# A change to a kernel

A Trainium2 kernel in raw Bass. Each change is traced through the code before it is run; then its result is given, and at the end why.

## The inputs

From the reference program:

~~~python
kernel_name = 'mk_adaln_d1_jaxref_r8_846b46'
_drawn_inputs = setup_inputs
def setup_inputs(seed: int=0):
    np.random.seed(seed)
    _w = jnp.asarray
    def _L0_attn_setup():
        import jax, jax.numpy as jnp
        import numpy as np
        N_FILTERS = 128
        N_HEADS = 16
        key = jax.random.key(seed)
        k1, k2, k3 = jax.random.split(key, 3)
        x = jax.random.normal(k1, (8, 128, N_FILTERS), dtype=jnp.float32)
        w_qkv = jax.random.normal(k2, (N_FILTERS, N_FILTERS * 3), dtype=jnp.float32) * (0.02 / N_FILTERS) ** 0.5
        w_out = jax.random.normal(k3, (N_FILTERS, N_FILTERS), dtype=jnp.float32) * (0.02 / N_FILTERS) ** 0.5
        return {'x': x, 'w_qkv': w_qkv, 'w_out': w_out}
    _L0_attn_in = _L0_attn_setup()
    def _L0_ffn_setup():
        import jax, jax.numpy as jnp
        import numpy as np
        TOP_K = 2
        EPS = 1e-20
        def _moe(x, w_router, w_gate, w_up, w_down):
            B, S, D = x.shape
            E = w_router.shape[1]
            xf = x.reshape(-1, D)
            T = xf.shape[0]
            scores = jax.nn.softmax(xf @ w_router, axis=-1)
            topk_w, topk_idx = jax.lax.top_k(scores, TOP_K)
            topk_w = topk_w / (jnp.sum(topk_w, axis=-1, keepdims=True) + EPS)
            comb = jnp.zeros((T, E), dtype=xf.dtype).at[jnp.arange(T)[:, None], topk_idx].set(topk_w)
            g = jnp.einsum('td,edh->eth', xf, w_gate)
            u = jnp.einsum('td,edh->eth', xf, w_up)
            h = jax.nn.silu(g) * u
            out_e = jnp.einsum('eth,ehd->etd', h, w_down)
            y = jnp.einsum('etd,te->td', out_e, comb)
            return y.reshape(B, S, D)
        key = jax.random.key(seed)
        ks = jax.random.split(key, 5)
        B, S, D, E, H = (2, 256, 128, 8, 176)
        sd = 1.0 / np.sqrt(D)
        sh = 1.0 / np.sqrt(H)
        return {'x': jax.random.normal(ks[0], (B, S, D), dtype=jnp.float32), 'w_router': jax.random.normal(ks[1], (D, E), dtype=jnp.float32) * sd, 'w_gate': jax.random.normal(ks[2], (E, D, H), dtype=jnp.float32) * sd, 'w_up': jax.random.normal(ks[3], (E, D, H), dtype=jnp.float32) * sd, 'w_down': jax.random.normal(ks[4], (E, H, D), dtype=jnp.float32) * sh}
    _L0_ffn_in = _L0_ffn_setup()
    _L0_c = _w((lambda *s: np.random.randn(*s).astype(np.float32) * 0.05)(8, 128))
    _L0_wmod = _w((lambda *s: np.random.randn(*s).astype(np.float32) * 0.05)(128, 6 * 128) * 128 ** (-0.5))
    _d = {'L0_attn_x': _L0_attn_in['x'], 'L0_attn_w_qkv': _L0_attn_in['w_qkv'], 'L0_attn_w_out': _L0_attn_in['w_out'], 'L0_ffn_w_router': _L0_ffn_in['w_router'], 'L0_ffn_w_gate': _L0_ffn_in['w_gate'], 'L0_ffn_w_up': _L0_ffn_in['w_up'], 'L0_ffn_w_down': _L0_ffn_in['w_down'], 'L0_c': _L0_c, 'L0_wmod': _L0_wmod}
    _x0 = _d['L0_attn_x']
    _d['L0_attn_x'] = jax.random.normal(jax.random.fold_in(jax.random.key(seed), 1), (8, 512, 128), dtype=_x0.dtype)
    del _x0
    return _d
def setup_inputs(seed=0):
    import zlib
    import numpy as np
    out = dict(_drawn_inputs(seed))
    spreads = {}
    factors = {'L0_attn_w_qkv': 22.25, 'L0_attn_w_out': 22.821}
    for name, (base, spread) in spreads.items():
        noise = np.random.default_rng([zlib.crc32(name.encode()), seed]).standard_normal(out[name].shape)
        drawn = base * np.exp(spread * noise) if base else spread * noise
        out[name] = jnp.asarray(drawn.astype(out[name].dtype))
    for name, factor in factors.items():
        out[name] = (out[name] * factor).astype(out[name].dtype)
    return out
~~~

## The kernel

This version passes the check below. Parts that the changes do not touch are left out, as marked.

~~~python
from contextlib import ExitStack
import concourse.bass as bass
from concourse import mybir
F32 = mybir.dt.float32
F32R = mybir.dt.float32r
BF16 = mybir.dt.bfloat16
ALU = mybir.AluOpType
ACT = mybir.ActivationFunctionType
AX = mybir.AxisListType
def adaln_block(nc, x, w_qkv, w_out, w_router, w_gate, w_up, w_down, c, wmod, out):
    B, N, C = x.shape
    E, _, HID = w_gate.shape
    H = 16
    DH = C // H
    P = 128
    CH = N // P
    G = 4
    NG = H // G
    SLOTS = NG * CH
    AHEAD = 8
    DRAIN = SLOTS - AHEAD
    NEXT_BLOCK = 4
    BACK = 5
    LAG = 3
    HIDDEN = 4
    PAIRS = H // 2
    SCORES = 3
    NJ = wmod.shape[1] // C
    SA, CA, GA, SB, CB, GB = range(NJ)
    KT = E * HID // P
    KQ = 6 * DH
    KM = KQ + 3
    KS = P // 2
    VW = 32
    SHARE = 2
    ROOM = VW // SHARE
    NO = NG // SHARE
    OCH = CH // NO
    INV_SCALE = float(C) ** -0.5
    LN_EPS, TOPK_EPS, GATE_MIN = 1e-5, 1e-20, 0.25
    Q_HIGH, Q_MID, Q_LOW = 0, 1, 2
    K_LOW, K_HIGH, K_MID = 0, 1, 2
    STORES = 2 * 3
    LOADS = 2
    def schedule(b):
        plan = {(0, 2): ("max1", b), (4, 2): ("max2", b), (8, 2): ("max3", b), (12, 1): ("max0", b + 1),
                (3, 0): ("o0", b - 1), (4, 0): ("o1", b - 1), (5, 0): ("attnT", b - 1), (6, 0): ("proj", b - 1),
                (8, 0): ("v", b + 1), (10, 0): ("x1T", b - 1), (11, 0): ("router", b - 1), (14, 0): ("xT", b + 2),
                (15, 0): ("combT", b - 1)}
        if b == 0:
            plan.update({(0, 0): ("xT", 1), (1, 0): ("q", 1), (2, 0): ("k", 1)})
        else:
            plan.update({(1, 0): ("q", b + 1), (2, 0): ("k", b + 1)})
        return {at: task for at, task in sorted(plan.items()) if 0 <= task[1] < B}
    PROJECT = ("xT", "q", "k", "v")
    OUTPUT = ("o0", "o1", "attnT", "proj", "x1T", "router", "combT")
    BEFORE = PROJECT + ("max0",)
    TURNS = [(b, at) for b in range(B) for at in schedule(b)]
    def misc_use(b, at):
        return len(BEFORE) + TURNS.index((b, at))
    def tail_use(n):
        return len(BEFORE) + len(TURNS) + n
    TAIL = OUTPUT
    TAIL_AT = {(0, 1): "o0", (1, 0): "o1", (2, 1): "attnT", (3, 0): "proj",
               (6, 1): "x1T", (7, 1): "router", (10, 1): "combT"}
    UNITS = SLOTS * G
    TURN = {"row": G * (1 + AHEAD) + 2, "col": G * 1 + 2}
    def score_bank(kind, u):
        return (u + (SCORES - UNITS % SCORES) * (u >= TURN[kind])) % SCORES
    def score_distance(kind, u):
        return next(d for d in range(1, 2 * SCORES) if score_bank(kind, (u - d) % UNITS) == score_bank(kind, u))
    EXPERT_ROWS = [[(e, max(0, e * HID - P * k), min(P, (e + 1) * HID - P * k))
                    for e in range(E) if e * HID < P * (k + 1) and (e + 1) * HID > P * k] for k in range(KT)]
    def ring_distance(k):
        if k >= HIDDEN:
            return HIDDEN
        return k + KT - max(j for j in range(KT) if j % HIDDEN == k)
    ctx = ExitStack()
    with ctx:
        def sb(name, shape, dt=F32):
            return ctx.enter_context(nc.sbuf_tensor(name, shape, dt))
        def sem(name):
            return ctx.enter_context(nc.semaphore(name))
        def dram(name, shape, dt):
            return nc.dram_tensor(name, shape, dt, kind="Internal").ap()
        q_scr = dram("q_scr", (2, KS, PAIRS, N), BF16)
        k_scr = dram("k_scr", (2, KS, PAIRS, N), BF16)
        max_scr = dram("max_scr", (G * 3 * CH, P), BF16)
        h2T_scr = dram("h2T_scr", (B, C, N), F32)
        combT_scr = dram("combT_scr", (B, E, N), F32)
        wqkv_sb = sb("wqkv_sb", [C, 3 * C])
        wqk_sb = sb("wqk_sb", [C, 2, C])
        wo_sb = sb("wo_sb", [C, C])
        wr_sb = sb("wr_sb", [C, E])
        wmod_sb = sb("wmod_sb", [C, NJ * C])
        c_sb = sb("c_sb", [B, C])
        c_act = sb("c_act", [B, C])
        unused = sb("unused", [B, C])
        cT = sb("cT", [C, B])
        mod = sb("mod", [C, NJ, B])
        mod_tmp = sb("mod_tmp", [C, 2, 2, B])
        ga_rows = sb("ga_rows", [P, B, C])
        ident = sb("ident", [P, P])
        ident16 = sb("ident16", [P, P], BF16)
        neg_half = sb("neg_half", [P, (B - 1) * CH])
        w_raw = sb("w_raw", [P, E * HID])
        wg_hi, wg_lo, wu_hi, wu_lo, wd_hi, wd_lo = (
            sb(n, [P, KT, C], F32R) for n in ("wg_hi", "wg_lo", "wu_hi", "wu_lo", "wd_hi", "wd_lo"))
        bn1 = sb("bn1", [P, B, CH, 6])
        mv1 = sb("mv1", [P, B, CH, 2])
        ve1 = sb("ve1", [P, B, CH])
        negmean1 = sb("negmean1", [P, B, CH])
        shift1 = sb("shift1", [P, B, CH])
        rstd1 = sb("rstd1", [P, B, CH])
        xn = sb("xn", [P, CH, C])
        hT = sb("hT", [C, N])
        q_parts = sb("q_parts", [P, 3, N], BF16)
        k_parts = sb("k_parts", [P, 3, N], BF16)
        q_rest = sb("q_rest", [P, N])
        k_rest = sb("k_rest", [P, N])
        q_stack = [sb(f"q_stack{i}", [P, PAIRS, N], BF16) for i in range(2)]
        k_stack = [sb(f"k_stack{i}", [P, PAIRS, N], BF16) for i in range(2)]
        v_aug = [sb(f"v_aug{i}", [P, CH, H, VW]) for i in range(2)]
        negmax = [sb(f"negmax{i}", [P, G, CH]) for i in range(2)]
        negmax_rest = sb("negmax_rest", [P, G, CH])
        negmax_parts = sb("negmax_parts", [P, G, 3, CH], BF16)
        more_rows = sb("more_rows", [KS - KQ, 2, C], BF16)
        negmax_T = sb("negmax_T", [G * 3 * CH, P], BF16)
        probs = [sb(f"probs{i}", [P, G, N]) for i in range(2)]
        oT = [sb(f"oT{i}", [P, NO, N]) for i in range(2)]
        sums_inv = sb("sums_inv", [P, CH, H])
        attn = sb("attn", [P, CH, C])
        attnT = sb("attnT", [C, N])
        wo_ga = sb("wo_ga", [C, C])
        bn2 = sb("bn2", [P, CH, 6])
        mv2 = sb("mv2", [P, CH, 2])
        ve2 = sb("ve2", [P, CH])
        negmean2 = sb("negmean2", [P, CH])
        shift2 = sb("shift2", [P, CH])
        rstd2 = sb("rstd2", [P, CH])
        x1n = sb("x1n", [P, CH, C])
        h2T = sb("h2T", [C, N])
        r_max = sb("r_max", [P, CH])
        r_logit = sb("r_logit", [P, CH, E])
        r_exp = sb("r_exp", [P, CH, E])
        r_sum = sb("r_sum", [P, CH])
        r_inv = sb("r_inv", [P, CH])
        r_score = sb("r_score", [P, CH, 2 * E])
        r_sorted = sb("r_sorted", [P, CH, E])
        r_top = sb("r_top", [P, CH, E])
        r_without = sb("r_without", [P, CH, 2 * E])
        r_den = sb("r_den", [P, CH])
        r_den_eps = sb("r_den_eps", [P, CH])
        r_den_inv = sb("r_den_inv", [P, CH])
        r_picked = sb("r_picked", [P, CH, E])
        comb = sb("comb", [P, CH, E])
        combT = sb("combT", [E, N])
        x_all = sb("x_all", [P, B, CH, C])
        gate_act = [probs[0][:, i, :] for i in range(2)]
        weighed = [probs[1][:, i, :] for i in range(2)]
        yT = probs[0][:, 2, :]
        h_raw = oT[0][:, 0, :]
        result = probs[1][:, 2, :]
        gated = [probs[i][:, 3, :] for i in range(2)]
        spread = [stack_sb[:, 2 * i:2 * i + 2, :].rearrange("p i n -> p (i n)").bitcast(F32)
                  for stack_sb in (q_stack[0], k_stack[0], q_stack[1]) for i in range(PAIRS // 2)][0:KT]
        h_hi, h_lo = ([sb(f"{n}{i}", [C, N], F32R) for i in range(2)] for n in ("h_hi", "h_lo"))
        hid_hi, hid_lo = ([sb(f"{n}{i}", [P, N], F32R) for i in range(HIDDEN)] for n in ("hid_hi", "hid_lo"))
        def bank(name):
            return ctx.enter_context(nc.psum_tensor(name, [P, N], F32))
        s_row = [bank(f"s_row{i}") for i in range(SCORES)]
        s_col = [bank(f"s_col{i}") for i in range(SCORES)]
        o_acc = bank("o_acc")
        misc = bank("misc")
        misc_f = misc[:]
        misc_16 = misc[:].bitcast(BF16)
        def k_bank(b):
            return s_row[SCORES - 1][:] if isinstance(b, int) and b == 0 else misc_f
        g_ps, u_ps = ([a[:], b[:]] for a, b in (s_row[0:2], s_col[0:2]))
        y_ps = o_acc[:]
        ga_banks = [s_col[0], s_col[2]]
        names = """
            c_loaded wqkv_loaded wo_loaded wr_loaded wmod_loaded w_loaded x0_loaded x_loaded
            ident_zeroed ident_ready ident16_ready half_ready
            v_zeroed v_const more_ready more_stored top_const wqk_ready
            c_silu cT_ready mod_full mod_step mod_ready w_high w_split
            ln1_bn ln1_mv ln1_step ln1_ready ln1_scaled xn_ready
            hT_ready q_high k_high q_rest_ready k_rest_ready q_mid k_mid q_split k_split q_step k_step v_ready
            q_stored k_stored stacked_first stacked
            misc_full row_ready row_max max_split maxT_ready max_stored max_loaded
            col_ready exp_done pv_done o_saved
            sums_ready attn_ready attnT_ready wo_ga_ready x1_ready
            ln2_bn ln2_mv ln2_step ln2_ready ln2_scaled x1n_ready h2T_ready h2T_kept
            r_max_ready r_logit_ready r_exp_ready r_sum_ready r_inv_ready r_score_ready r_sorted_ready
            r_top_ready r_without_ready r_den_ready r_den_inv_ready comb_step combT_ready combT_kept
            h_loaded h_high h_split gate_ready up_ready gate_acted gated_ready weighed_ready
            hid_high hid_split down_done yT_ready y_back result_ready result_stored waited
        """.split()
        names += [f"spread{k}_loaded" for k in range(KT)]
        s = {n: sem(n) for n in names}
        block = ctx.enter_context(nc.Block())
        def over_batches(eng, body):
            for b in range(B):
                body(b, b % 2, b == 0, b == B - 1)
        def group(b, n):
            return NG * b + n
        @block.sync
        def _(sp):
            by_rows = "b (k p) c -> p b k c"
            sp.dma_start(x_all[:, 0:1, :, :], x[0:1].rearrange(by_rows, p=P)).then_inc(s["x0_loaded"], 16)
            sp.dma_start(c_sb[:], c).then_inc(s["c_loaded"], 16)
            sp.dma_start(wmod_sb[:], wmod).then_inc(s["wmod_loaded"], 16)
            sp.dma_start(wqkv_sb[:], w_qkv).then_inc(s["wqkv_loaded"], 16)
            sp.dma_start(x_all[:, 1:B, :, :], x[1:B].rearrange(by_rows, p=P)).then_inc(s["x_loaded"], 16)
            sp.dma_start(wr_sb[:], w_router).then_inc(s["wr_loaded"], 16)
            def store_parts(b, scr, pairs, mid, split, stored):
                sp.wait_ge(s[mid], b + 1)
                for i, pair in enumerate(pairs):
                    if i == 2:
                        sp.wait_ge(s[split], b + 1)
                    for a in range(2):
                        to = scr[a, 2 * DH * i:2 * DH * (i + 1)].rearrange("(t d) r n -> (d r) t n", d=DH)
                        sp.dma_start(to, pair[64 * a:64 * (a + 1)]).then_inc(s[stored], 16)
            def load_stacks(b, par):
                if isinstance(b, int) and b == 0:
                    sp.wait_ge(s["more_stored"], 16 * 4)
                sp.wait_ge(s["q_stored"], 16 * STORES * (b + 1))
                sp.wait_ge(s["k_stored"], 16 * STORES * (b + 1))
                if not (isinstance(b, int) and b == 0):
                    sp.wait_ge(s["max_stored"], 16 * (group(b - 1, 2) + 1))
                for r0, r1, stacked in ((0, G // 2, "stacked_first"), (G // 2, PAIRS, "stacked")):
                    for stack_sb, scr in ((q_stack[par], q_scr), (k_stack[par], k_scr)):
                        sp.dma_start(stack_sb[:, r0:r1, :], scr.rearrange("a m r n -> (a m) r n")[:, r0:r1]).then_inc(s[stacked], 16)
# ... lines 234 to 243 left out
            def keep_h2T(b):
                sp.wait_ge(s["h2T_ready"], b + 1)
                sp.sem_inc(s["waited"])
                sp.dma_start(h2T_scr[bass.ds(b, 1)].rearrange("o c n -> c (o n)"), h2T[:]).then_inc(s["h2T_kept"], 16)
            def keep_combT(b):
                sp.wait_ge(s["combT_ready"], b + 2)
                sp.sem_inc(s["waited"])
                sp.dma_start(combT_scr[bass.ds(b, 1)].rearrange("o e n -> e (o n)"), combT[:]).then_inc(s["combT_kept"], 16)
# ... lines 252 to 256 left out
            def fetch_h(b):
                if isinstance(b, int) and b == 0:
                    sp.wait_ge(s["attn_ready"], NO * (B - 1))
                else:
                    sp.wait_ge(s["h_split"], b)
                sp.wait_ge(s["h2T_kept"], 16 * (b + 1))
                sp.sem_inc(s["waited"])
                sp.dma_start(h_raw, h2T_scr[bass.ds(b, 1)].rearrange("o c n -> c (o n)")).then_inc(s["h_loaded"], 16)
# ... lines 265 to 284 left out
            def load_weights(i):
                if i:
                    sp.wait_ge(s["w_split"], i)
                if i < 2:
                    sp.dma_start(w_raw[:].rearrange("d (e h) -> d e h", e=E), (w_gate, w_up)[i].rearrange("e d h -> d e h")).then_inc(s["w_loaded"], 16)
                else:
                    sp.dma_start(w_raw[:].rearrange("p (k d) -> p k d", k=KT),
                                 w_down.rearrange("e h d -> (e h) d").rearrange("(k p) d -> p k d", p=P)).then_inc(s["w_loaded"], 16)
            def body(b, par, first, last):
                if not last:
                    stack(b + 1, 1 - par)
                if first:
                    load_weights(0)
                if last:
                    load_weights(1)
                    load_weights(2)
                if not first:
                    keep_h2T(b - 1)
                if last:
                    fetch_h(0)
                    for k in range(PAIRS):
                        spread_weights(0, k)
                if not first:
                    keep_combT(b - 1)
            over_batches(sp, body)
            def store_result(b):
                sp.wait_ge(s["result_ready"], b + 1)
                sp.sem_inc(s["waited"])
                sp.dma_start(out[bass.ds(b, 1)].rearrange("o (k p) c -> p (o k) c", p=P),
                             result.rearrange("p (k c) -> p k c", c=C)).then_inc(s["result_stored"], 16)
# ... lines 315 to 340 left out
            def constants(par):
                nc.gpsimd.memset(v_aug[par][:], 0.0).then_inc(s["v_zeroed"], 1)
                pool.wait_ge(s["v_zeroed"], par + 1)
                nc.gpsimd.memset(v_aug[par][:, :, :, ROOM + DH], 1.0).then_inc(s["v_const"], 1)
            def ln_factors(n, mv, ve, negmean, rstd, shift, ln):
                pool.wait_ge(s[f"{ln}_mv"], n + 1)
                pool.sem_inc(s["waited"])
                nc.gpsimd.tensor_scalar(ve, mv[:, :, 1], LN_EPS, None, ALU.add)
                nc.gpsimd.tensor_scalar(negmean, mv[:, :, 0], -1.0, None, ALU.mult).then_inc(s[f"{ln}_step"], 1)
                pool.wait_ge(s[f"{ln}_step"], 2 * n + 1)
                nc.gpsimd.tensor_tensor(rstd, ve, neg_half[:, 0:rstd.shape[1]], ALU.pow).then_inc(s[f"{ln}_step"], 1)
                pool.wait_ge(s[f"{ln}_step"], 2 * n + 2)
                nc.gpsimd.tensor_tensor(shift, negmean, rstd, ALU.mult).then_inc(s[f"{ln}_ready"], 1)
            def normalise(b, out_sb, rstd, shift, ln, ready):
                whole = [P, CH, C]
                nc.gpsimd.tensor_tensor(out_sb[:], x_all[:, bass.ds(b, 1), :, :].rearrange("p o k c -> p (o k) c"),
                                        rstd.unsqueeze(2).to_broadcast(whole), ALU.mult).then_inc(s[f"{ln}_scaled"], 1)
                pool.wait_ge(s[f"{ln}_scaled"], b + 1)
                nc.gpsimd.tensor_tensor(out_sb[:], out_sb[:], shift.unsqueeze(2).to_broadcast(whole), ALU.add).then_inc(s[ready], 1)
            def normalise1(b):
                if isinstance(b, int) and b < 2:
                    pool.wait_ge(s["ln1_ready"], b + 1)
                if not (isinstance(b, int) and b == 0):
                    pool.wait_ge(s["hT_ready"], b)
                flat = "p o k -> p (o k)"
                normalise(b, xn, rstd1[:, bass.ds(b, 1), :].rearrange(flat), shift1[:, bass.ds(b, 1), :].rearrange(flat), "ln1", "xn_ready")
            def normalise2(b):
                pool.wait_ge(s["ln2_ready"], b + 1)
                normalise(b, x1n, rstd2[:], shift2[:], "ln2", "x1n_ready")
            def ln1_factors(n, b0, b1):
                flat = "p b k -> p (b k)"
                ln_factors(n, mv1[:, b0:b1].rearrange("p b k m -> p (b k) m"), ve1[:, b0:b1].rearrange(flat), negmean1[:, b0:b1].rearrange(flat),
                           rstd1[:, b0:b1].rearrange(flat), shift1[:, b0:b1].rearrange(flat), "ln1")
            def low_part(b, low, rest, middle, mid, done):
                pool.wait_ge(s[mid], b + 1)
                nc.gpsimd.tensor_tensor(low, rest[:], middle, ALU.subtract).then_inc(s[done], 1)
            def split_weights(i):
                pool.wait_ge(s["w_high"], i + 1)
                nc.gpsimd.tensor_tensor((wg_lo, wu_lo, wd_lo)[i][:].rearrange("p k c -> p (k c)"), w_raw[:],
                                        (wg_hi, wu_hi, wd_hi)[i][:].rearrange("p k c -> p (k c)"), ALU.subtract).then_inc(s["w_split"], 1)
# ... lines 381 to 395 left out
            def fold_ga(b):
                pool.wait_ge(s["wo_loaded"], 16 * H)
                if not (isinstance(b, int) and b == 0):
                    pool.wait_ge(s["x1_ready"], b)
                nc.gpsimd.tensor_tensor(wo_ga[:], wo_sb[:], ga_rows[:, bass.ds(b, 1), :].rearrange("p o c -> p (o c)"), ALU.mult).then_inc(s["wo_ga_ready"], 1)
            def score(b):
                pool.wait_ge(s["r_inv_ready"], b + 1)
                nc.gpsimd.tensor_tensor(r_score[:, :, 0:E], r_exp[:], r_inv[:].unsqueeze(2).to_broadcast([P, CH, E]), ALU.mult).then_inc(s["r_score_ready"], 1)
            def denominator(b):
                pool.wait_ge(s["r_sorted_ready"], b + 1)
                pool.sem_inc(s["waited"])
                nc.gpsimd.tensor_copy(r_top[:, :, 0:2], r_sorted[:, :, 0:2]).then_inc(s["r_top_ready"], 1)
                nc.gpsimd.tensor_tensor(r_den[:], r_sorted[:, :, 0], r_sorted[:, :, 1], ALU.add).then_inc(s["r_den_ready"], 1)
                pool.wait_ge(s["r_den_ready"], 2 * b + 1)
                pool.sem_inc(s["waited"])
                nc.gpsimd.tensor_scalar(r_den_eps[:], r_den[:], TOPK_EPS, None, ALU.add).then_inc(s["r_den_ready"], 1)
            def combine(b):
                pool.wait_ge(s["r_without_ready"], b + 1)
                nc.gpsimd.tensor_tensor(r_picked[:], r_score[:, :, 0:E], r_without[:, :, 0:E], ALU.subtract).then_inc(s["comb_step"], 1)
                pool.wait_ge(s["comb_step"], 2 * b + 1)
                pool.wait_ge(s["r_den_inv_ready"], b + 1)
                pool.wait_ge(s["combT_ready"], b + 1)
                nc.gpsimd.tensor_tensor(comb[:], r_picked[:], r_den_inv[:].unsqueeze(2).to_broadcast([P, CH, E]), ALU.mult).then_inc(s["comb_step"], 1)
            def low_q(b):
                low_part(b, q_parts[:, Q_LOW, :], q_rest, q_parts[:, Q_MID, :], "q_mid", "q_split")
            def low_k(b):
                low_part(b, k_parts[:, K_LOW, :], k_rest, k_parts[:, K_MID, :], "k_mid", "k_split")
            def split(b, n, rest, high, middle, low):
                pool.wait_ge(s[f"{n}_rest_ready"], b + 1)
                pool.wait_ge(s[f"{n}_stored"], 16 * STORES * b)
                pool.sem_inc(s["waited"])
                nc.gpsimd.tensor_copy(high, rest[:]).then_inc(s[f"{n}_high"], 1)
                pool.wait_ge(s[f"{n}_high"], b + 1)
                nc.gpsimd.tensor_tensor(rest[:], rest[:], high, ALU.subtract).then_inc(s[f"{n}_step"], 1)
                pool.wait_ge(s[f"{n}_step"], b)
                pool.sem_inc(s["waited"])
                nc.gpsimd.tensor_copy(middle, rest[:]).then_inc(s[f"{n}_mid"], 1)
                low_part(b, low, rest, middle, f"{n}_mid", f"{n}_split")
            def split_q(b):
                split(b, "q", q_rest, q_parts[:, Q_HIGH, :], q_parts[:, Q_MID, :], q_parts[:, Q_LOW, :])
            def split_k(b):
                split(b, "k", k_rest, k_parts[:, K_HIGH, :], k_parts[:, K_MID, :], k_parts[:, K_LOW, :])
            pool.wait_ge(s["half_ready"], 1)
            ln1_factors(0, 0, 1)
            normalise1(0)
            pool.wait_ge(s["ident_ready"], 1)
            nc.gpsimd.tensor_copy(ident16[:], ident[:]).then_inc(s["ident16_ready"], 1)
            constants(0)
            low_q(0)
            low_k(0)
            ln1_factors(1, 1, B)
            constants(1)
            nc.gpsimd.memset(r_score[:, :, E:2 * E], -5.0)
            nc.gpsimd.memset(r_top[:], -5.0).then_inc(s["top_const"], 1)
            split_max(0, 0)
            pool.wait_ge(s["mod_ready"], 3)
            def body(b, par, first, last):
                if first:
                    normalise1(1)
                split_max(b, 1)
                if last:
                    split_weights(0)
                else:
                    split_q(b + 1)
                if not last:
                    split_k(b + 1)
                split_max(b, 2)
                if not first:
                    fold_ga(b - 1)
                if last:
                    split_weights(1)
                split_max(b, 3)
                if not first:
                    ln_factors(b - 1, mv2[:], ve2[:], negmean2[:], rstd2[:], shift2[:], "ln2")
                    normalise2(b - 1)
                if b + 2 < B:
                    normalise1(b + 2)
                if last:
                    split_weights(2)
                else:
                    split_max(b + 1, 0)
                if not first:
                    score(b - 1)
                    denominator(b - 1)
                    combine(b - 1)
            over_batches(pool, body)
            def hid_low(b, par, k):
                pool.wait_ge(s["hid_high"], KT * b + k + 1)
                nc.gpsimd.tensor_tensor(hid_lo[k % HIDDEN][:], weighed[(par + k) % 2], hid_hi[k % HIDDEN][:], ALU.subtract).then_inc(s["hid_split"], 1)
            def block_low(b, par):
                pool.wait_ge(s["h_high"], b + 1)
                pool.sem_inc(s["waited"])
                nc.gpsimd.tensor_tensor(h_lo[par][:], h_raw, h_hi[par][:],
                                        ALU.subtract).then_inc(s["h_split"], 1)
            def block_body(b, par, first, last):
                for k in range(KT - 1 if last else KT):
                    if first:
                        if k == 0:
                            fold_ga(B - 1)
                        elif k == 3:
                            ln_factors(B - 1, mv2[:], ve2[:], negmean2[:], rstd2[:], shift2[:], "ln2")
                        elif k == 7:
                            score(B - 1)
                        elif k == 8:
                            denominator(B - 1)
                            combine(B - 1)
                    if k == NEXT_BLOCK and not last:
                        block_low(b + 1, 1 - par)
                    hid_low(b, par, k)
            block_low(0, 0)
            over_batches(pool, block_body)
        @block.scalar
        def _(act):
            act.wait_ge(s["c_loaded"], 16)
            nc.scalar.activation(c_act[:], c_sb[:], ACT.Silu).then_inc(s["c_silu"], 1)
            def load_table(function):
                nc.scalar.activation(unused[:], c_sb[:], function, scale=0.0)
            def exp(b, t, j):
                u = G * t + j
                act.wait_ge(s["col_ready"], UNITS * b + u + 1)
                if j == 0 and not (isinstance(b, int) and b == 0 and t < 2):
                    act.wait_ge(s["pv_done"], SLOTS * b + t - 1)
                nc.scalar.activation(probs[t % 2][:, j, :], s_col[score_bank("col", u)][:], ACT.Exp, scale=INV_SCALE).then_inc(s["exp_done"], 1)
            def save_o(b, par, m):
                act.wait_ge(s["pv_done"], SLOTS * b + SHARE * CH * (m + 1))
                nc.scalar.activation(oT[par][:, m, :], o_acc[:], ACT.Copy).then_inc(s["o_saved"], 1)
            def middle_part(b, middle, rest, rest_ready, mid):
                act.wait_ge(s[rest_ready], b + 1)
                nc.scalar.activation(middle, rest[:], ACT.Copy).then_inc(s[mid], 1)
            def store_max(b, n):
                act.wait_ge(s["maxT_ready"], group(b, n) + 1)
                nc.scalar.dma_start(max_scr, negmax_T[:]).then_inc(s["max_stored"], 16)
            def place_max(b, par, n):
                act.wait_ge(s["max_stored"], 16 * (group(b, n) + 1))
                rows = max_scr.rearrange("(r a s k) q -> a s r (k q)", r=2, a=2, s=3)
                for a in range(2):
                    nc.scalar.dma_start(q_stack[par][64 * a + KQ:64 * a + KM, 2 * n:2 * n + 2, :], rows[a]).then_inc(s["max_loaded"], 16)
            def evacuate(use, b, par, name):
                if name == "xT":
                    act.wait_ge(s["misc_full"], use + 1)
                    nc.scalar.activation(hT[:], misc_f, ACT.Identity, scale=mod[:, CA, bass.ds(b, 1)],
                                         bias=mod[:, SA, bass.ds(b, 1)]).then_inc(s["hT_ready"], 1)
                elif name == "q":
                    act.wait_ge(s["misc_full"], use + 1)
                    if not (isinstance(b, int) and b == 0):
                        act.wait_ge(s["q_split"], b)
                        nc.scalar.activation(q_rest[:], misc_f, ACT.Copy).then_inc(s["q_rest_ready"], 1)
                    else:
                        nc.scalar.activation(q_parts[:, Q_HIGH, :], misc_f, ACT.Copy).then_inc(s["q_high"], 1)
                elif name == "k":
                    act.wait_ge(s["misc_full"], use + 1)
                    if not (isinstance(b, int) and b == 0):
                        act.wait_ge(s["k_split"], b)
                        nc.scalar.activation(k_rest[:], k_bank(b), ACT.Copy).then_inc(s["k_rest_ready"], 1)
                    else:
                        nc.scalar.activation(k_parts[:, K_HIGH, :], k_bank(b), ACT.Copy).then_inc(s["k_high"], 1)
                elif name == "v":
                    act.wait_ge(s["misc_full"], use + 1)
                    nc.scalar.activation(v_aug[par][:, :, :, ROOM:ROOM + DH], misc_f.rearrange("p (k h d) -> p k h d", k=CH, h=H),
                                         ACT.Copy).then_inc(s["v_ready"], 1)
                elif name.startswith("max"):
                    act.wait_ge(s["misc_full"], use + 1)
                    k = group(b, int(name[3:]))
                    if not (isinstance(b, int) and b == 0 and name == "max0"):
                        act.wait_ge(s["max_loaded"], 32 * k)
                    nc.scalar.activation(negmax_T[:], misc_16[0:G * 3 * CH, 0:P], ACT.Copy).then_inc(s["maxT_ready"], 1)
                elif name == "attnT":
                    act.wait_ge(s["misc_full"], use + 1)
                    nc.scalar.activation(attnT[:], misc_f, ACT.Copy).then_inc(s["attnT_ready"], 1)
                elif name == "x1T":
                    act.wait_ge(s["misc_full"], use + 1)
                    if not (isinstance(b, int) and b == 0):
                        act.wait_ge(s["h2T_kept"], 16 * b)
                    nc.scalar.activation(h2T[:], misc_f, ACT.Identity, scale=mod[:, CB, bass.ds(b, 1)],
                                         bias=mod[:, SB, bass.ds(b, 1)]).then_inc(s["h2T_ready"], 1)
                elif name == "router":
                    act.wait_ge(s["r_logit_ready"], b + 1)
                    nc.scalar.activation(r_exp[:], r_logit[:], ACT.Exp).then_inc(s["r_exp_ready"], 1)
                elif name == "combT":
                    act.wait_ge(s["misc_full"], use + 1)
                    if not (isinstance(b, int) and b == 0):
                        act.wait_ge(s["combT_kept"], 16 * b)
                    nc.scalar.activation(combT[:], misc_f[0:E, :], ACT.Copy).then_inc(s["combT_ready"], 1)
            def split_weights(i):
                act.wait_ge(s["w_loaded"], 16 * (i + 1))
                nc.scalar.activation((wg_hi, wu_hi, wd_hi)[i][:].rearrange("p k c -> p (k c)"), w_raw[:], ACT.Copy).then_inc(s["w_high"], 1)
            def block_high(b, par):
                act.wait_ge(s["h_loaded"], 16 * (b + 1))
                nc.scalar.activation(h_hi[par][:], h_raw, ACT.Copy).then_inc(s["h_high"], 1)
            act.sem_inc(s["combT_ready"])
            act.wait_ge(s["mod_ready"], 1)
            act.wait_ge(s["v_const"], 1)
            for name in BEFORE:
                if name == "max0":
                    load_table(ACT.Exp)
                if name == "v":
                    middle_part(0, q_parts[:, Q_MID, :], q_rest, "q_rest_ready", "q_mid")
                    middle_part(0, k_parts[:, K_MID, :], k_rest, "k_rest_ready", "k_mid")
                evacuate(BEFORE.index(name), 0, 0, name)
                if name.startswith("max"):
                    store_max(0, int(name[3:]))
                    place_max(0, 0, int(name[3:]))
            ROUTER_EXP = (12, 0)
            STORE_MAX = {(1, 0): 1, (5, 0): 2, (9, 0): 3, (13, 0): 0}
            PLACE_MAX = {(2, 0): 1, (6, 0): 2, (10, 0): 3, (14, 0): 0}
            SPLIT_WEIGHTS = {(2, 1): 0, (6, 1): 1}
            def body(b, par, first, last):
                for t in range(SLOTS):
                    for half in range(3):
                        at = (t, half)
                        if at == (0, 0) and first:
                            act.wait_ge(s["v_const"], 2)
                        if half == 0 and t % (SHARE * CH) == 1 and not (last and t >= DRAIN):
                            if t > 1:
                                save_o(b, par, t // (SHARE * CH) - 1)
                            elif not first:
                                save_o(b - 1, 1 - par, NO - 1)
                        for table, step in ((STORE_MAX, store_max), (PLACE_MAX, place_max)):
                            n = table.get(at)
                            if n is None or (n == 0 and last):
                                continue
                            of, of_par = (b + 1, 1 - par) if n == 0 else (b, par)
                            if step is store_max:
                                step(of, n)
                            else:
                                step(of, of_par, n)
                        if half < 2:
                            exp(b, t, 2 * half)
                            exp(b, t, 2 * half + 1)
                        if last and at in SPLIT_WEIGHTS:
                            split_weights(SPLIT_WEIGHTS[at])
                        if at == ROUTER_EXP and not first:
                            evacuate(None, b - 1, 1 - par, "router")
                        name, of = schedule(b).get(at, (None, None))
                        if name not in (None, "router") and not (last and name in ("x1T", "combT")):
                            evacuate(misc_use(b, at), of, of % 2, name)
            over_batches(act, body)
            load_table(ACT.Silu)
            def hid_high(b, par, k, wait_ring):
                i = KT * b + k
                act.wait_ge(s["weighed_ready"], i + 1)
                if wait_ring:
                    act.wait_ge(s["down_done"], i + 1 - ring_distance(k))
                nc.scalar.activation(hid_hi[k % HIDDEN][:], weighed[(par + k) % 2], ACT.Copy).then_inc(s["hid_high"], 1)
            def scale_y(b):
                act.wait_ge(s["down_done"], KT * (b + 1))
                if not (isinstance(b, int) and b == 0):
                    act.wait_ge(s["y_back"], b)
                nc.scalar.activation(yT, y_ps, ACT.Copy, scale=mod[:, GB, bass.ds(b, 1)]).then_inc(s["yT_ready"], 1)
            def block_body(b, par, first, last):
                for k in range(KT):
                    i = KT * b + k
                    if k == LAG and not first:
                        scale_y(b - 1)
                    if first:
                        name = TAIL_AT.get((k, 0))
                        if name:
                            evacuate(tail_use(TAIL.index(name)), B - 1, 1, name)
                    act.wait_ge(s["gate_ready"], i + 1)
                    if not (first and k < 2):
                        act.wait_ge(s["gated_ready"], i - 1)
                    nc.scalar.activation(gate_act[(par + k) % 2], g_ps[(par + k) % 2], ACT.Silu).then_inc(s["gate_acted"], 1)
                    if k:
                        hid_high(b, par, k - 1, not (first and k - 1 < HIDDEN))
                    elif not first:
                        hid_high(b - 1, 1 - par, KT - 1, True)
                    if k == NEXT_BLOCK and not last:
                        block_high(b + 1, 1 - par)
                    if first:
                        name = TAIL_AT.get((k, 1))
                        if name:
                            evacuate(tail_use(TAIL.index(name)), B - 1, 1, name)
            over_batches(act, block_body)
            hid_high(B - 1, 1, KT - 1, True)
            scale_y(B - 1)
        @block.vector
        def _(dve):
            def bn_stats(b, bn, k):
                return nc.vector.bn_stats(bn[:, k, :], x_all[:, bass.ds(b, 1), k, :].rearrange("p o c -> p (o c)"))
            def bn_aggregate(b, bn, mv, bn_done):
                dve.wait_ge(s[bn_done], b + 1)
                dve.sem_inc(s["waited"])
                for k in range(CH):
                    last = nc.vector.bn_aggr(mv[:, k, :], bn[:, k, :])
                return last
            def ln1_stats(b):
                for k in range(CH):
                    last = bn_stats(b, bn1[:, b], k)
                last.then_inc(s["ln1_bn"], 1)
                last = bn_aggregate(b, bn1[:, b], mv1[:, b], "ln1_bn")
                if b in (0, B - 1):
                    last.then_inc(s["ln1_mv"], 1)
            def row_max(b, par, t, j):
                n, qc = t // CH, t % CH
                u = G * t + j
                dve.wait_ge(s["row_ready"], UNITS * b + u + 1)
                if qc == 0 and j == 0 and not (isinstance(b, int) and b == 0 and n < 2):
                    dve.wait_ge(s["max_split"], 4 * (group(b, n) - 1))
                nc.vector.tensor_reduce(negmax[n % 2][:, j, qc:qc + 1], s_row[score_bank("row", u)][:], AX.X, ALU.max,
                                        negate=True).then_inc(s["row_max"], 1)
            def evacuate(use, b, par, name):
                if name == "q":
                    dve.wait_ge(s["q_high"], 1)
                    nc.vector.tensor_tensor(q_rest[:], misc_f, q_parts[:, Q_HIGH, :], ALU.subtract).then_inc(s["q_rest_ready"], 1)
                elif name == "k":
                    dve.wait_ge(s["k_high"], 1)
                    nc.vector.tensor_tensor(k_rest[:], k_bank(b), k_parts[:, K_HIGH, :], ALU.subtract).then_inc(s["k_rest_ready"], 1)
                elif name in ("o0", "o1"):
                    k = int(name[1])
                    dve.wait_ge(s["misc_full"], use + 1)
                    o = misc_f.rearrange("p (h w) -> p h w", w=ROOM)
                    inverse = sums_inv[:, OCH * k:OCH * (k + 1), :].rearrange("p k h -> p (k h)")
                    nc.vector.reciprocal(inverse, o[:, :, DH]).then_inc(s["sums_ready"], 1)
                    dve.wait_ge(s["sums_ready"], NO * b + k + 1)
                    nc.vector.tensor_tensor(attn[:, OCH * k:OCH * (k + 1), :].rearrange("p k (h d) -> p (k h) d", d=DH), o[:, :, 0:DH],
                                            inverse.unsqueeze(2).to_broadcast([P, OCH * H, DH]), ALU.mult).then_inc(s["attn_ready"], 1)
                elif name == "proj":
                    dve.wait_ge(s["misc_full"], use + 1)
                    row = x_all[:, bass.ds(b, 1), :, :].rearrange("p o k c -> p (o k c)")
                    nc.vector.tensor_tensor(row, misc_f, row, ALU.add).then_inc(s["x1_ready"], 1)
                elif name == "router":
                    logits = misc_f[:, 0:CH * E].rearrange("p (k e) -> p k e", e=E)
                    dve.wait_ge(s["misc_full"], use + 1)
                    nc.vector.tensor_reduce(r_max[:], logits, AX.X, ALU.max).then_inc(s["r_max_ready"], 1)
                    dve.wait_ge(s["r_max_ready"], b + 1)
                    nc.vector.tensor_tensor(r_logit[:], logits, r_max[:].unsqueeze(2).to_broadcast([P, CH, E]),
                                            ALU.subtract).then_inc(s["r_logit_ready"], 1)
            def drain_o(b, par, n):
                dve.wait_ge(s["pv_done"], SLOTS * b + SHARE * CH * (n + 1))
                nc.vector.tensor_copy(oT[par][:, n, :], o_acc[:]).then_inc(s["o_saved"], 1)
            def drain_split_down():
                dve.wait_ge(s["w_loaded"], 16 * 3)
                nc.vector.tensor_copy(wd_hi[:].rearrange("p k c -> p (k c)"), w_raw[:]).then_inc(s["w_high"], 1)
            def drain_first_block():
                dve.wait_ge(s["h_loaded"], 16)
                nc.vector.tensor_copy(h_hi[0][:], h_raw).then_inc(s["h_high"], 1)
            def drain_task(use, b, name):
                dve.wait_ge(s["misc_full"], use + 1)
                if name == "x1T":
                    dve.wait_ge(s["h2T_kept"], 16 * b)
                    nc.vector.tensor_scalar(h2T[:], misc_f, mod[:, CB, b:b + 1], mod[:, SB, b:b + 1], ALU.mult, ALU.add).then_inc(s["h2T_ready"], 1)
                elif name == "combT":
                    dve.wait_ge(s["combT_kept"], 16 * b)
                    nc.vector.tensor_copy(combT[:], misc_f[0:E, :]).then_inc(s["combT_ready"], 1)
            def ln2_stats(b, k):
                if k == 0:
                    dve.wait_ge(s["x1_ready"], b + 1)
                    dve.sem_inc(s["waited"])
                if k < CH - 1:
                    bn_stats(b, bn2, k)
                elif k < CH:
                    bn_stats(b, bn2, k).then_inc(s["ln2_bn"], 1)
                else:
                    bn_aggregate(b, bn2, mv2, "ln2_bn").then_inc(s["ln2_mv"], 1)
            def softmax_sum(b):
                dve.wait_ge(s["r_exp_ready"], b + 1)
                nc.vector.tensor_reduce(r_sum[:], r_exp[:], AX.X, ALU.add).then_inc(s["r_sum_ready"], 1)
                dve.wait_ge(s["r_sum_ready"], b + 1)
                nc.vector.reciprocal(r_inv[:], r_sum[:]).then_inc(s["r_inv_ready"], 1)
            def sort(b):
                dve.wait_ge(s["r_score_ready"], b + 1)
                dve.sem_inc(s["waited"])
                for k in range(CH):
                    last = nc.vector.max(r_sorted[:, k, :], r_score[:, k, 0:E])
                last.then_inc(s["r_sorted_ready"], 1)
            def pick(b):
                dve.wait_ge(s["r_top_ready"], b + 1)
                dve.sem_inc(s["waited"])
                for k in range(CH):
                    last = nc.vector.match_replace(r_without[:, k, :], r_top[:, k, :], r_score[:, k, :], 0.0)
                last.then_inc(s["r_without_ready"], 1)
            def denominator(b):
                dve.wait_ge(s["r_den_ready"], 2 * (b + 1))
                nc.vector.reciprocal(r_den_inv[:], r_den_eps[:]).then_inc(s["r_den_inv_ready"], 1)
            dve.wait_ge(s["x0_loaded"], 16)
            ln1_stats(0)
            dve.wait_ge(s["mod_full"], 1)
            nc.vector.tensor_copy(cT[:], s_col[0][:, 0:B]).then_inc(s["cT_ready"], 1)
            dve.wait_ge(s["wqkv_loaded"], 16)
            for i in range(2):
                last = nc.vector.tensor_copy(wqk_sb[:, i, :].rearrange("c (a d r) -> c a d r", a=2, d=DH),
                                             wqkv_sb[:, C * i:C * (i + 1)].rearrange("c (r a d) -> c a d r", a=2, d=DH))
            last.then_inc(s["wqk_ready"], 1)
            dve.wait_ge(s["mod_full"], 2)
            nc.vector.tensor_copy(mod[:].rearrange("p j b -> p (j b)"), s_col[1][:, 0:NJ * B]).then_inc(s["mod_step"], 1)
            dve.wait_ge(s["mod_step"], 1)
            nc.vector.tensor_scalar(mod[:, CA, :], mod[:, CA, :], 1.0, None, ALU.add)
            nc.vector.tensor_scalar(mod[:, CB, :], mod[:, CB, :], 1.0, None, ALU.add).then_inc(s["mod_ready"], 1)
            g, twice, size = mod[:, GA::GB - GA, :], mod_tmp[:, 0], mod_tmp[:, 1]
            nc.vector.tensor_scalar(twice, g, 0.0, 2.0, ALU.is_ge, ALU.mult).then_inc(s["mod_step"], 1)
# ... lines 786 to 800 left out
            last.then_inc(s["mod_ready"], 1)
            for t in range(AHEAD):
                for j in range(G):
                    row_max(0, 0, t, j)
            LN2_STATS = {(6, 1): (0, 1), (7, 0): (2, 3), (7, 1): (4,)}
            SPLIT_DOWN, FIRST_BLOCK = (11, 0), (14, 1)
            ROUTE = {(12, 1): softmax_sum, (13, 0): sort, (13, 1): pick, (14, 0): denominator}
            def body(b, par, first, last):
                for t in range(SLOTS):
                    for half in range(3):
                        for j in range(2 * half, 2 * half + 2) if half < 2 else ():
                            if t < SLOTS - AHEAD:
                                row_max(b, par, t + AHEAD, j)
                            elif not last:
                                row_max(b + 1, 1 - par, t + AHEAD - SLOTS, j)
                        at = (t, half)
                        if not first:
                            for step in LN2_STATS.get(at, ()):
                                ln2_stats(b - 1, step)
                            if at in ROUTE:
                                ROUTE[at](b - 1)
                        name, of = schedule(b).get(at, (None, None))
                        if last and half == 0 and t >= DRAIN and t % (SHARE * CH) == 1:
                            drain_o(b, par, t // (SHARE * CH) - 1)
                        if last and at == SPLIT_DOWN:
                            drain_split_down()
                        if last and at == FIRST_BLOCK:
                            drain_first_block()
                        if last and name in ("x1T", "combT"):
                            drain_task(misc_use(b, at), b - 1, name)
                        if name not in (None, "q", "k"):
                            evacuate(misc_use(b, at), of, of % 2, name)
            dve.wait_ge(s["top_const"], 1)
            over_batches(dve, body)
            def finish(b):
                dve.wait_ge(s["y_back"], b + 1)
                if not (isinstance(b, int) and b == 0):
                    dve.wait_ge(s["result_stored"], 16 * b)
                nc.vector.tensor_tensor(result, misc_f, x_all[:, bass.ds(b, 1), :, :].rearrange("p o k c -> p (o k c)"),
                                        ALU.add).then_inc(s["result_ready"], 1)
# ... lines 841 to 887 left out
        def _(pe):
# ... lines 889 to 1003 left out
            FIRST_ROWS = CH + 2
            for name in BEFORE:
                if name == "q":
                    pe.wait_ge(s["wqk_ready"], 1)
                if name == "v":
                    free(0, "q")
                elif name == "max0":
                    free(0, "k")
                    free(0, "v")
                elif name == "q":
                    free(0, "xT")
                if name == "max0":
                    pe.wait_ge(s["mod_ready"], 2)
                    for b in range(B):
# ... lines 1018 to 1024 left out
                task(0, 0, name)
            for t in range(FIRST_ROWS, AHEAD):
                for j in range(G):
                    row_scores(0, 0, t, j)
            pe.wait_ge(s["mod_ready"], 3)
            before = "max0", 0
            def body(b, par, first, last):
                def turn(at):
                    nonlocal before
                    name, of = schedule(b).get(at, (None, None))
                    if name is None:
                        return
                    free(before[1], before[0])
                    task(of, of % 2, name)
                    before = name, of
                for t in range(SLOTS):
                    def scores(j):
                        if t < SLOTS - AHEAD:
                            row_scores(b, par, t + AHEAD, j)
                        elif not last:
                            row_scores(b + 1, 1 - par, t + AHEAD - SLOTS, j)
                    for half in range(2):
                        for j in range(2 * half, 2 * half + 2):
                            scores(j)
                            col_scores(b, par, t, j)
                        turn((t, half))
                    if t > 0:
                        weigh(b, par, t - 1)
                    elif not first:
                        weigh(b - 1, 1 - par, SLOTS - 1)
                    turn((t, 2))
# ... lines 1056 to 1058 left out
            def product(out_ps, w_hi, w_lo, k, hi, lo, start, stop):
                nc.tensor.matmul(out_ps, w_hi[:, k, :], hi[:], start=start, stop=False)
                nc.tensor.matmul(out_ps, w_hi[:, k, :], lo[:], start=False, stop=False)
                return nc.tensor.matmul(out_ps, w_lo[:, k, :], hi[:], start=False, stop=stop)
            def down(b, k):
                pe.wait_ge(s["hid_split"], KT * b + k + 1)
                if k == 0:
                    if isinstance(b, int) and b == 0:
                        pe.wait_ge(s["o_saved"], NO * B)
                    else:
                        pe.wait_ge(s["yT_ready"], b)
                product(y_ps, wd_hi, wd_lo, k, hid_hi[k % HIDDEN], hid_lo[k % HIDDEN],
                        start=(k == 0), stop=(k == KT - 1)).then_inc(s["down_done"], 1)
            def back(b):
                pe.wait_ge(s["yT_ready"], b + 1)
                if isinstance(b, int) and b == 0:
                    free(B - 1, "combT")
                else:
                    pe.wait_ge(s["result_ready"], b)
                for k in range(CH):
                    last = nc.tensor.transpose(misc_f[:, P * k:P * (k + 1)], yT[:, P * k:P * (k + 1)], ident[:])
                last.then_inc(s["y_back"], 1)
            def tail_task(name):
                if name is None:
                    return
                n = TAIL.index(name)
                if n:
                    free(B - 1, TAIL[n - 1])
                else:
                    free(B - 2, "combT")
                task(B - 1, 1, name)
# ... lines 1090 to 1117 left out
_INS = ['L0_attn_x', 'L0_attn_w_qkv', 'L0_attn_w_out', 'L0_ffn_w_router', 'L0_ffn_w_gate', 'L0_ffn_w_up', 'L0_ffn_w_down', 'L0_c', 'L0_wmod']
def kernel(**inputs):
# ... lines 1120 to 1124 left out
    for name in _INS:
        a = np.ascontiguousarray(inputs[name])
        arrays[f"in_{name}"] = a
        args.append(nc.dram_tensor(f"in_{name}", a.shape, mybir.dt.from_np(a.dtype), kind="ExternalInput").ap())
    out = nc.dram_tensor("out", inputs["L0_attn_x"].shape, F32, kind="ExternalOutput").ap()
# ... lines 1130 to 1132 left out
~~~

## The check

Each version is built for the chip and then run in the instruction-level simulator with its race detector on. The run must end, and the outputs must be finite and agree with the reference within bounds. A version can fail by a data race, a semaphore race, a deadlock, NaN or inf, wrong values, a read of memory that it has not written, or a refusal by the build. The simulator fills memory that was never written with NaN and refuses most reads of bytes that still belong to an earlier tile. The race detector takes semaphore waits and drains, with what follows from them, as order. Queue order serves between TensorE's matmuls and transposes, except in the row-tile case below; on another engine it does not order a compute instruction's write after an earlier compute instruction's read, whatever the distance. It also counts as data races, when nothing orders them, two engines on one PSUM bank and 32-partition quadrant, reads included; two matmuls from different row tiles of one tiling mode into one bank and quadrant; and two Pool instructions in which different Q7 cores both read or both write the same 16 partitions, the cores being counted from each operand's start partition. A wait on an engine's compute instruction covers its earlier compute instructions. Most reads of SBUF or PSUM bytes last written under another tensor's name are refused, padding included.

## Change 1, to the kernel above

~~~diff
--- before.py
+++ after.py
@@ -17,7 +17,7 @@
     G = 4
     NG = H // G
     SLOTS = NG * CH
-    AHEAD = 8
+    AHEAD = 7
     DRAIN = SLOTS - AHEAD
     NEXT_BLOCK = 4
     BACK = 5
@@ -43,7 +43,7 @@
     STORES = 2 * 3
     LOADS = 2
     def schedule(b):
-        plan = {(0, 2): ("max1", b), (4, 2): ("max2", b), (8, 2): ("max3", b), (12, 1): ("max0", b + 1),
+        plan = {(1, 2): ("max1", b), (5, 2): ("max2", b), (9, 2): ("max3", b), (13, 1): ("max0", b + 1),
                 (3, 0): ("o0", b - 1), (4, 0): ("o1", b - 1), (5, 0): ("attnT", b - 1), (6, 0): ("proj", b - 1),
                 (8, 0): ("v", b + 1), (10, 0): ("x1T", b - 1), (11, 0): ("router", b - 1), (14, 0): ("xT", b + 2),
                 (15, 0): ("combT", b - 1)}
~~~

### Trace

1. The diff in order:
 - Hunk 1: `AHEAD = 8` becomes 7. It feeds `DRAIN = SLOTS - AHEAD`, `TURN["row"] = G * (1 + AHEAD) + 2` (row banks `s_row`), the `range(AHEAD)` prologues of vector and tensor, and the `t < SLOTS - AHEAD` tests in both bodies.
 - Hunk 2: in `schedule`, max1, max2 and max3 move from (0,2), (4,2), (8,2) to (1,2), (5,2), (9,2), and max0 of block b+1 moves from (12,1) to (13,1). These use the `misc` bank, `misc_full`, `maxT_ready`, `negmax_T` and `max_scr`.

2. Constants. The shapes are N=512, C=128, B=8, so CH=4, NG=4, SLOTS=16 and UNITS=64. DRAIN goes from 8 to 9. The drain test is `t >= DRAIN and t % (SHARE * CH) == 1`, and t is 1 or 9 for the modulus 8. At t=9, 9>=9 holds as 9>=8 did. The scalar side's `not (last and t >= DRAIN)` skips at the same t. Both sides still agree on who saves `o_acc`.

3. Does slot coverage of row scores still work? The vector prologue does slots 0..6. Body t=0 does slot 7, t=8 does slot 15, and t=9 starts slot 0 of b+1, reaching slot 6 at t=15. The next block then begins at 7. No slot is lost or doubled. The tensor side uses the same tests, and its prologue `range(FIRST_ROWS, AHEAD)` is now only slot 6 (FIRST_ROWS=6).

4. Row banks: TURN["row"] = 4*8+2 = 34 instead of 38. Unit 34 is slot 8, j=2, handled at t=1, half 1. `score_bank` jumps by SCORES - 64%3 = 2 there, and both engines compute the bank from that same function. The bank-free waits lie in `row_scores`, which is left out. Nothing printed breaks here.

5. Do the moved plan keys collide? (1,2), (5,2), (9,2) and (13,1) are unused by the other entries, so no task is overwritten. TURNS is derived from the plan, so `misc_use` counts follow on all engines.

6. Is group 1's maximum ready for its new place? Group 1 covers slots 4..7, and slot 7's row maxima come during t=0 on the vector engine. The transpose at (1,2) comes after that, so this move by itself matches the smaller lead.

7. Who consumes the transposed maxima, and at which turn? The scalar body has `STORE_MAX = {(1, 0): 1, (5, 0): 2, (9, 0): 3, (13, 0): 0}` and `PLACE_MAX = {(2, 0): 1, ...}`. Neither table is in the diff. `store_max` begins with `act.wait_ge(s["maxT_ready"], group(b, n) + 1)`. The only printed increment of `maxT_ready` is the activation in the scalar engine's own `evacuate` for names starting with "max".

8. Scalar run by hand, b=0. The prologue evacuates max0, so `maxT_ready` = 1, and `store_max(0, 0)` waits for 1, which is met. Body t=0: exps for j 0..3; turns (0,0) xT and no turn at (0,2) any more. Then at = (1,0): `save_o` is skipped because t=1 and `first`. Next, table STORE_MAX gives n=1, so `store_max(0, 1)` waits for `maxT_ready` >= 2. The evacuation of max1 is issued at (1,2), two half-turns later in the same queue.

9. Can something else supply that second increment? The evacuation stands behind the wait in one in-order instruction stream. The Trainium skill says ScalarE's queue is strict FIFO, so no later activation passes it. The lone `act.sem_inc` goes to `combT_ready`. The value stays 1.

10. In the old plan, (0,2) evacuated max1 before (1,0), giving 2 in time. The same inversion now repeats at (5,0) against (5,2), (9,0) against (9,2), and (13,0) against (13,1). The middle and last trips are never reached.

11. Effect on neighbours: with the scalar engine stuck, `exp_done` stops after slot 0 and the q and k copies of block 1 never issue. `split_q(1)` on Pool waits on `q_rest_ready`, so the other engines stop in turn. No store to `out` happens.

12. Weighing: the bank shift and slot lead close on the printed lines, apart from hidden waits. The wait for `maxT_ready` 2 ahead of its only producer on its own queue is met on every schedule, early in block 0. No earlier race follows from the printed changes, so a hang is forecast.

Verdict before the run: it deadlocks (chance of passing: 2 in 100).

### Result

The version deadlocked.

~~~text
DeadlockException: Deadlock detected!
simulate(): machine quiescent with 39 timeline(s) still parked — deadlock:
  core 0 I-105: parked on SemWait { wait: SyncWait { sync_type: semaphore, id: 136, ant_name: Some("q_mid"), wait_mode: sem_ge_imm, wait_value: Some(2), wait_reg: None }, receive_overhead_ns: 0 }
  core 0 I-1753: parked on SemWait { wait: SyncWait { sync_type: semaphore, id: 151, ant_name: Some("maxT_ready"), wait_mode: sem_ge_imm, wait_value: Some(2), wait_reg: None }, receive_overhead_ns: 4 }
  core 0 I-4055: parked on SemWait { wait: SyncWait { sync_type: semaphore, id: 148, ant_name: Some("row_ready"), wait_mode: sem_ge_imm, wait_value: Some(36), wait_reg: None }, receive_overhead_ns: 7 }
[cut]
~~~

## Trying a fix

Steps 7 to 9 found this: `I-1753`, parked on `maxT_ready` at 2, is `store_max(0, 1)` at (1, 0). The `q_mid` 2 and `row_ready` 36 waits look like its followers; the message is cut. Both `STORE_MAX` and `PLACE_MAX` must move one slot with `schedule`.

~~~diff
--- before.py
+++ after.py
@@ -597,6 +597,6 @@
                     place_max(0, 0, int(name[3:]))
             ROUTER_EXP = (12, 0)
-            STORE_MAX = {(1, 0): 1, (5, 0): 2, (9, 0): 3, (13, 0): 0}
-            PLACE_MAX = {(2, 0): 1, (6, 0): 2, (10, 0): 3, (14, 0): 0}
+            STORE_MAX = {(2, 0): 1, (6, 0): 2, (10, 0): 3, (14, 0): 0}
+            PLACE_MAX = {(3, 0): 1, (7, 0): 2, (11, 0): 3, (15, 0): 0}
             SPLIT_WEIGHTS = {(2, 1): 0, (6, 1): 1}
             def body(b, par, first, last):
~~~

Every store now follows its evacuation: (1,2) before (2,0), (5,2) before (6,0), (9,2) before (10,0), (13,1) before (14,0). Placement at (3,0), (7,0), (11,0) and (15,0) still precedes column slots 4, 8, 12 and the next block's slot 0, and each `max_loaded` count is issued before its wait. Left-out waits in `row_scores`, `col_scores` and `free` could still assume the old order or lead, so a second fault remains possible; a pass is more likely. Chance of passing: 77 in 100.

The patched version passed the check.

The run confirms that moving both tables removes the deadlock, with the smaller lead and the new turns kept; the patched version was not run on a chip. The patch cures the fault and adds no wait. It gives up a slot of slack: each group's placement now comes one slot, not two, before its first column scores. The try's claim that `PLACE_MAX` must move is too strong. With its old turns it would share each turn with the moved store, and the loop over the two tables takes `store_max` first, so the wait for `max_stored` in `place_max` would still follow the store in issue order. The two table lines were not tested apart.

## Why change 1 failed

The deciding rule is the code's own issue order, together with the Trainium skill's statement that ScalarE's queue is strict FIFO: a wait cannot be met by an increment issued behind it on the same queue. Before the change, the turns in `schedule` and those in `STORE_MAX` agreed only in their literals; no line ties one table to the other. The repair realigns them and silences no check. A chip would hang too.

The trace in hindsight. Both forecasts were right. Steps 7 to 9 decided the first run and hold. In step 12 the words "is met on every schedule" are right only in the sense that the scalar engine always comes to that wait; the wait is never satisfied. Step 11's spread of the stall agrees with the other parked waits that were shown. The doubts about left-out waits, in step 4 and in the try's forecast, are settled for the simulator by the patched version, which passed with the new lead and bank turn. No second fault showed.

To carry over. When a schedule table moves the turn at which an engine produces a semaphore count, check every separate table on the same engine whose step waits for that count, and compare the new turns in issue order.
